# Four-layer fused graph network in raw Bass: the hand-off that frees adjacency ring slots for the next column block

A Trainium2 kernel in raw Bass, reviewed for correctness before it was run.

## The reference

~~~python
import numpy as np
import jax
import jax.numpy as jnp
def _softmax(x, axis=-1):
    return jax.nn.softmax(x, axis=axis)
def _gelu(x):
    return jax.nn.gelu(x, approximate=True)
def _silu(x):
    return jax.nn.silu(x)
def _sigmoid(x):
    return jax.nn.sigmoid(x)
def _layernorm(x, axis=-1, eps=1e-05):
    m = jnp.mean(x, axis=axis, keepdims=True)
    v = jnp.var(x, axis=axis, keepdims=True)
    return (x - m) / jnp.sqrt(v + eps)
def _scatter_add(tgt, idx, src, axis=0):
    return tgt.at[idx].add(src)
def _segment_sum(src, seg, n):
    return jax.ops.segment_sum(src, seg, n)
kernel_name = 'mk_adj_preln_d4_adj_r2_681554'
def setup_inputs(seed: int=0):
    np.random.seed(seed)
    _w = jnp.asarray
    def _rec_inputs():
        import jax
        import jax.numpy as jnp
        _gk = jax.random.key(seed)
        x = -0.000929 + 1 * jax.random.normal(jax.random.fold_in(_gk, 1), (4096, 128), jnp.float32)
        _w = (1.0 + jnp.arange(4096, dtype=jnp.float32)) ** (-0.5)
        _w = _w / _w.mean()
        _pij = jnp.clip(0.000976562 * _w[:, None] * _w[None, :], 0.0, 1.0)
        _a = jax.random.uniform(jax.random.fold_in(_gk, 2), (4096, 4096)) < _pij
        _a = jnp.logical_or(_a, jnp.eye(4096, dtype=bool))
        _af = _a.astype(jnp.float32)
        _af = _af * jax.random.uniform(jax.random.fold_in(_gk, 3), (4096, 4096), jnp.float32, 0.05, 1)
        adj = _af
        return (x, adj)
    x, adj = _rec_inputs()
    def _L0_gnn_setup():
        import jax, jax.numpy as jnp
        import numpy as np
        N = 4096
        F_IN = 128
        F_OUT = 128
        key = jax.random.key(seed)
        k1, k2, k3, k4, k5 = jax.random.split(key, 5)
        x = jax.random.normal(k1, (N, F_IN), dtype=jnp.float32)
        adj = jax.random.uniform(k2, (N, N), dtype=jnp.float32)
        kernel = jax.random.normal(k3, (F_IN, F_OUT), dtype=jnp.float32) * 0.05
        bias = jax.random.normal(k4, (F_OUT,), dtype=jnp.float32) * 0.05
        beta = jax.random.uniform(k5, (N,), dtype=jnp.float32)
        return {'x': x, 'adj': adj, 'kernel': kernel, 'bias': bias, 'beta': beta}
    _L0_gnn_all = _L0_gnn_setup()
    _L0_gnn_in = {k: v for k, v in _L0_gnn_all.items() if k in ('kernel', 'bias', 'beta')}
    del _L0_gnn_all
    def _L1_gnn_setup():
        import jax, jax.numpy as jnp
        import numpy as np
        N = 5000
        D = 128
        DENSITY = 0.003
        key = jax.random.key(seed)
        k1, k2, k3 = jax.random.split(key, 3)
        inputs = jax.random.normal(k1, (N, D), dtype=jnp.float32)
        u = jax.random.uniform(k2, (N, N), dtype=jnp.float32)
        adj = jnp.where(u < DENSITY, u * (1.0 / DENSITY), 0.0) + jnp.eye(N, dtype=jnp.float32)
        H_v = jax.random.normal(k3, (D, 1), dtype=jnp.float32) * 0.1
        return {'inputs': inputs, 'adj': adj, 'H_v': H_v}
    _L1_gnn_all = _L1_gnn_setup()
    _L1_gnn_in = {k: v for k, v in _L1_gnn_all.items() if k in ('H_v',)}
    del _L1_gnn_all
    def _L2_gnn_setup():
        import jax, jax.numpy as jnp
        import numpy as np
        IN_DIM = 128
        OUT_DIM = 128
        N = 8192
        key = jax.random.key(seed)
        k_x, k_adj, k_w, k_b = jax.random.split(key, 4)
        x = jax.random.normal(k_x, (N, IN_DIM), dtype=jnp.float32)
        adj = jax.random.uniform(k_adj, (N, N), dtype=jnp.float32)
        bound = 1.0 / np.sqrt(2 * IN_DIM)
        W = jax.random.uniform(k_w, (OUT_DIM, 2 * IN_DIM), dtype=jnp.float32, minval=-bound, maxval=bound)
        b = jax.random.uniform(k_b, (OUT_DIM,), dtype=jnp.float32, minval=-bound, maxval=bound)
        return {'x': x, 'adj': adj, 'W': W, 'b': b}
    _L2_gnn_all = _L2_gnn_setup()
    _L2_gnn_in = {k: v for k, v in _L2_gnn_all.items() if k in ('W', 'b')}
    del _L2_gnn_all
    def _L3_gnn_setup():
        import jax, jax.numpy as jnp
        import numpy as np
        N, IN, H, C = (2048, 128, 4, 32)
        HC = H * C
        EDGE_P = 0.008
        def _linear_params(key, fan_in, fan_out, bias=True):
            k1, k2 = jax.random.split(key)
            lim = 1.0 / np.sqrt(fan_in)
            W = jax.random.uniform(k1, (fan_in, fan_out), jnp.float32, -lim, lim)
            if not bias:
                return W
            b = jax.random.uniform(k2, (fan_out,), jnp.float32, -lim, lim)
            return (W, b)
        def _transformer_conv(x, adj, Wq, bq, Wk, bk, Wv, bv, Ws, bs, Wb):
            n = x.shape[0]
            q = (x @ Wq + bq).reshape(n, H, C)
            k = (x @ Wk + bk).reshape(n, H, C)
            v = (x @ Wv + bv).reshape(n, H, C)
            attn = jnp.einsum('nhc,mhc->hnm', q, k) / np.float32(np.sqrt(C))
            mask = adj == 0.0
            neg = jnp.where(mask[None], -jnp.inf, attn)
            m = jnp.max(neg, axis=-1, keepdims=True)
            all_inf = jnp.isneginf(m)
            e = jnp.where(mask[None], 0.0, jnp.exp(neg - jnp.where(all_inf, 0.0, m)))
            denom = jnp.sum(e, axis=-1, keepdims=True)
            alpha = e / jnp.where(denom == 0.0, 1.0, denom)
            out = jnp.einsum('hnm,mhc->hnc', alpha, v)
            out = jnp.transpose(out, (1, 2, 0)).reshape(n, C * H)
            x_r = x @ Ws + bs
            beta = jax.nn.sigmoid(jnp.concatenate([out, x_r, out - x_r], axis=-1) @ Wb)
            return beta * x_r + (1.0 - beta) * out
        key = jax.random.key(seed)
        ks = jax.random.split(key, 7)
        x = jax.random.normal(ks[0], (N, IN), jnp.float32)
        adj = (jax.random.uniform(ks[1], (N, N)) < EDGE_P).astype(jnp.float32)
        Wq, bq = _linear_params(ks[2], IN, HC)
        Wk, bk = _linear_params(ks[3], IN, HC)
        Wv, bv = _linear_params(ks[4], IN, HC)
        Ws, bs = _linear_params(ks[5], IN, HC)
        Wb = _linear_params(ks[6], 3 * HC, 1, bias=False)
        return dict(x=x, adj=adj, Wq=Wq, bq=bq, Wk=Wk, bk=bk, Wv=Wv, bv=bv, Ws=Ws, bs=bs, Wb=Wb)
    _L3_gnn_all = _L3_gnn_setup()
    _L3_gnn_in = {k: v for k, v in _L3_gnn_all.items() if k in ('Wq', 'bq', 'Wk', 'bk', 'Wv', 'bv', 'Ws', 'bs', 'Wb')}
    del _L3_gnn_all
    return {'x': x, 'adj': adj, 'L0_gnn_kernel': _L0_gnn_in['kernel'], 'L0_gnn_bias': _L0_gnn_in['bias'], 'L0_gnn_beta': _L0_gnn_in['beta'], 'L1_gnn_H_v': _L1_gnn_in['H_v'], 'L2_gnn_W': _L2_gnn_in['W'], 'L2_gnn_b': _L2_gnn_in['b'], 'L3_gnn_Wq': _L3_gnn_in['Wq'], 'L3_gnn_bq': _L3_gnn_in['bq'], 'L3_gnn_Wk': _L3_gnn_in['Wk'], 'L3_gnn_bk': _L3_gnn_in['bk'], 'L3_gnn_Wv': _L3_gnn_in['Wv'], 'L3_gnn_bv': _L3_gnn_in['bv'], 'L3_gnn_Ws': _L3_gnn_in['Ws'], 'L3_gnn_bs': _L3_gnn_in['bs'], 'L3_gnn_Wb': _L3_gnn_in['Wb']}
def reference(x, adj, L0_gnn_kernel, L0_gnn_bias, L0_gnn_beta, L1_gnn_H_v, L2_gnn_W, L2_gnn_b, L3_gnn_Wq, L3_gnn_bq, L3_gnn_Wk, L3_gnn_bk, L3_gnn_Wv, L3_gnn_bv, L3_gnn_Ws, L3_gnn_bs, L3_gnn_Wb):
    import jax
    import jax.numpy as jnp
    def _L0_gnn_ref(x, adj, kernel, bias, beta):
        import jax, jax.numpy as jnp
        import numpy as np
        N = 4096
        F_IN = 128
        F_OUT = 128
        inv_deg = 1.0 / (jnp.sum(adj, axis=1) + beta)
        agg = adj @ x + beta[:, None] * x
        out = inv_deg[:, None] * agg @ kernel + bias
        return out
    def _L1_gnn_ref(inputs, adj, H_v):
        import jax, jax.numpy as jnp
        import numpy as np
        N = 5000
        D = 128
        DENSITY = 0.003
        score = jnp.squeeze(inputs @ H_v, axis=-1)
        mask = adj != 0.0
        logits = jnp.where(mask, adj * score[None, :], -1e+30)
        weights = jax.nn.softmax(logits, axis=-1)
        output = weights @ inputs
        return output
    def _L2_gnn_ref(x, adj, W, b):
        import jax, jax.numpy as jnp
        import numpy as np
        IN_DIM = 128
        OUT_DIM = 128
        N = 8192
        h_N = jnp.matmul(adj, x)
        h_cat = jnp.concatenate([x, h_N], axis=-1)
        out = jnp.maximum(jnp.einsum('nd,od->no', h_cat, W) + b, 0.0)
        return out
    def _L3_gnn_ref(x, adj, Wq, bq, Wk, bk, Wv, bv, Ws, bs, Wb):
        import jax, jax.numpy as jnp
        import numpy as np
        N, IN, H, C = (2048, 128, 4, 32)
        HC = H * C
        EDGE_P = 0.008
        def _linear_params(key, fan_in, fan_out, bias=True):
            k1, k2 = jax.random.split(key)
            lim = 1.0 / np.sqrt(fan_in)
            W = jax.random.uniform(k1, (fan_in, fan_out), jnp.float32, -lim, lim)
            if not bias:
                return W
            b = jax.random.uniform(k2, (fan_out,), jnp.float32, -lim, lim)
            return (W, b)
        def _transformer_conv(x, adj, Wq, bq, Wk, bk, Wv, bv, Ws, bs, Wb):
            n = x.shape[0]
            q = (x @ Wq + bq).reshape(n, H, C)
            k = (x @ Wk + bk).reshape(n, H, C)
            v = (x @ Wv + bv).reshape(n, H, C)
            attn = jnp.einsum('nhc,mhc->hnm', q, k) / np.float32(np.sqrt(C))
            mask = adj == 0.0
            neg = jnp.where(mask[None], -jnp.inf, attn)
            m = jnp.max(neg, axis=-1, keepdims=True)
            all_inf = jnp.isneginf(m)
            e = jnp.where(mask[None], 0.0, jnp.exp(neg - jnp.where(all_inf, 0.0, m)))
            denom = jnp.sum(e, axis=-1, keepdims=True)
            alpha = e / jnp.where(denom == 0.0, 1.0, denom)
            out = jnp.einsum('hnm,mhc->hnc', alpha, v)
            out = jnp.transpose(out, (1, 2, 0)).reshape(n, C * H)
            x_r = x @ Ws + bs
            beta = jax.nn.sigmoid(jnp.concatenate([out, x_r, out - x_r], axis=-1) @ Wb)
            return beta * x_r + (1.0 - beta) * out
        return _transformer_conv(x, adj, Wq, bq, Wk, bk, Wv, bv, Ws, bs, Wb)
    h = jnp.maximum(_layernorm(x, axis=-1), 0.0)
    x = x + _L0_gnn_ref(h, adj, L0_gnn_kernel, L0_gnn_bias, L0_gnn_beta)
    h = jnp.maximum(_layernorm(x, axis=-1), 0.0)
    x = x + _L1_gnn_ref(h, adj, L1_gnn_H_v)
    h = jnp.maximum(_layernorm(x, axis=-1), 0.0)
    x = x + _L2_gnn_ref(h, adj, L2_gnn_W, L2_gnn_b)
    h = jnp.maximum(_layernorm(x, axis=-1), 0.0)
    x = x + _L3_gnn_ref(h, adj, L3_gnn_Wq, L3_gnn_bq, L3_gnn_Wk, L3_gnn_bk, L3_gnn_Wv, L3_gnn_bv, L3_gnn_Ws, L3_gnn_bs, L3_gnn_Wb)
    return x
_drawn_inputs = setup_inputs
def setup_inputs(seed=0):
    import zlib
    import numpy as np
    out = dict(_drawn_inputs(seed))
    spreads = {}
    factors = {'L2_gnn_b': 3.331,
     'L3_gnn_Wq': 8.0,
     'L3_gnn_bq': 24.098,
     'L3_gnn_Wk': 8.0,
     'L3_gnn_bk': 64.0,
     'L3_gnn_bv': 3.605,
     'L3_gnn_bs': 3.023}
    for name, (base, spread) in spreads.items():
        noise = np.random.default_rng([zlib.crc32(name.encode()), seed]).standard_normal(out[name].shape)
        drawn = base * np.exp(spread * noise) if base else spread * noise
        out[name] = jnp.asarray(drawn.astype(out[name].dtype))
    for name, factor in factors.items():
        out[name] = (out[name] * factor).astype(out[name].dtype)
    return out
~~~

## The kernel before

This version deadlocked:

~~~text
DeadlockException: Deadlock detected!
simulate(): machine quiescent with 38 timeline(s) still parked — deadlock:
  core 0 I-105: parked on SemWait { wait: SyncWait { sync_type: semaphore, id: 154, ant_name: Some("slot_used0_3"), wait_mode: sem_ge_reg, wait_value: None, wait_reg: Some("SP_SP_stream_fori_72_i_snap_75") }, receive_overhead_ns: 0 }
  core 0 I-1100: parked on SemWait { wait: SyncWait { sync_type: semaphore, id: 146, ant_name: Some("slot_full0_3"), wait_mode: sem_ge_reg, wait_value: None, wait_reg: Some("DVE_tmp_1090") }, receive_overhead_ns: 7 }
  core 0 I-1102: parked on DeviceAcquire { device: Engine { engine: DVE, component: WAIT_STAGE }, role: OTHER, parts: DeviceParts { mask: 65535, mode: 0 } }
  core 0 I-1989: parked on DeviceAcquire { device: Engine { engine: PE, component: WAIT_STAGE }, role: OTHER, parts: DeviceParts { mask: 65535, mode: 0 } }
  core 0 I-1989: parked on SemWait { wait: SyncWait { sync_type: semaphore, id: 146, ant_name: Some("slot_full0_3"), wait_mode: sem_ge_reg, wait_value: None, wait_reg: Some("PE_tmp_1959") }, receive_overhead_ns: 29 }
  core 0 I-1990: parked on DeviceAcquire { device: Engine { engine: PE, component: WAIT_STAGE }, role: OTHER, parts: DeviceParts { mask: 65535, mode: 0 } }
  core 0 I-1991: parked on DeviceAcquire { device: Engine { engine: PE, component: WAIT_STAGE }, role: OTHER, parts: DeviceParts { mask: 65535, mode: 0 } }
[cut]
~~~

~~~python
from contextlib import ExitStack
import numpy as np
import concourse.bass as bass
from concourse import mybir
F32 = mybir.dt.float32
BF16 = mybir.dt.bfloat16
ALU = mybir.AluOpType
ACT = mybir.ActivationFunctionType
AX = mybir.AxisListType
P = 128
N = 4096
T = N // P
NB = 8
BW = N // NB
TB = BW // P
NQ = 4
MQ = T // NQ
H = 4
C = P // H
PW = 2 * P
NP = N // PW
EPS = 1e-5
NEG = -1e30
SCALE = float(np.float32(1.0) / np.float32(np.sqrt(C)))
def build(nc, x, adj, adj_blocks, k0, b0, beta, hv, w2, b2, wq, bq, wkvs, bkvs, wb, out, kv_table):
    ctx = ExitStack()
    with ctx:
        def sb(name, shape, dt=F32):
            return ctx.enter_context(nc.sbuf_tensor(name, shape, dt))
        def sem(name):
            return ctx.enter_context(nc.semaphore(name))
        x_sb = sb("x_sb", [P, T, P])
        h_sb = sb("h_sb", [P, T, P])
        stats = sb("stats", [P, T, 6])
        rstd = sb("rstd", [P, T])
        nmean = sb("nmean", [P, T])
        lnw = sb("lnw", [P, 4, T])
        ident = sb("ident", [P, P])
        ones = sb("ones", [P, P])
        zeros = sb("zeros", [P, P])
        k0_sb = sb("k0_sb", [P, P])
        w2_sb = sb("w2_sb", [P, 2, P])
        hv_sb = sb("hv_sb", [P, 1])
        hvb = sb("hvb", [P, P])
        b0_bc = sb("b0_bc", [P, P])
        b2_bc = sb("b2_bc", [P, P])
        beta_sb = sb("beta_sb", [P, T])
        wq_sb = sb("wq_sb", [P, P])
        bq_sb = sb("bq_sb", [P, 1])
        wkvs_sb = sb("wkvs_sb", [P, 3 * P])
        bkvs_bc = sb("bkvs_bc", [P, 3 * P])
        wb_bc = sb("wb_bc", [P, 3 * P])
        hmask = sb("hmask", [P, H])
        h_t = sb("h_t", [P, 2, P])
        hT = sb("hT", [P, 2, P])
        aggT = sb("aggT", [P, BW])
        work = sb("work", [P, 30 * 1024])
        ring = work[:, 0:4 * 4096].rearrange("p (q m n) -> p q m n", q=NQ, m=MQ)
        selfterm = work[:, 16384:20480].rearrange("p (t f) -> p t f", t=T)
        degp = work[:, 20480:22528].rearrange("p (q n) -> p q n", q=NQ)
        upd = work[:, 22528:23040].rearrange("p (t f) -> p t f", t=TB)
        upd2 = work[:, 23040:23552].rearrange("p (t f) -> p t f", t=TB)
        inv = work[:, 23552:23556]
        rows = work[:, 0:8192].rearrange("p (b m) -> p b m", b=2)
        logit = work[:, 8192:16384].rearrange("p (b m) -> p b m", b=2)
        neg = work[:, 16384:18432].bitcast(BF16)
        score = work[:, 18432:22528]
        probT = work[:, 22528:23552].rearrange("p (b c n) -> p b c n", b=2, c=4)
        mx = work[:, 23552:23554]
        nmx = work[:, 23554:23556]
        den = work[:, 23556:23558]
        rden = work[:, 23558:23560]
        S = work[:, 0:16384].rearrange("p (j h m) -> p j h m", j=NP, h=H)
        vstore = work[:, 16384:20480].rearrange("p (j c f) -> p j c f", j=NP, c=2)
        qT = work[:, 20480:24576]
        kvg = work[:, 24576:25088].rearrange("p (c f) -> p c f", c=2)
        mrow = work[:, 25088:25344]
        mneg = work[:, 25344:25600]
        kT = work[:, 25600:25856]
        qz = work[:, 25856:26368].rearrange("p (h n) -> p h n", h=H)
        e = work[:, 26368:27392].rearrange("p (h m) -> p h m", h=H)
        eT = work[:, 27392:28416].rearrange("p (c h n) -> p c h n", c=2, h=H)
        vs = work[:, 28416:28672].rearrange("p (c f) -> p c f", c=2)
        kvrow = work[:, 28672:29184].rearrange("p (b f) -> p b f", b=2)
        outT = work[:, 29184:29312]
        o = work[:, 29312:29440]
        dif = work[:, 29440:29568]
        junk = work[:, 29568:29696]
        fin = work[:, 29696:29824]
        sm = work[:, 29824:29952]
        xr = h_sb
        ps = ctx.enter_context(nc.psum_tensor("ps", [P, 8, 512], F32))
        ld = sem("ld")
        cst = sem("cst")
        chain = sem("chain")
        block = ctx.enter_context(nc.Block())
        stat_done = [sem(f"stat_done{k}") for k in range(4)]
        ln_ready = [sem(f"ln_ready{k}") for k in range(4)]
        var_ready = [sem(f"var_ready{k}") for k in range(4)]
        std_ready = [sem(f"std_ready{k}") for k in range(4)]
        ht_ready = [sem(f"ht_ready{k}") for k in range(4)]
        ht_copied = [sem(f"ht_copied{k}") for k in range(4)]
        tr_done = [sem(f"tr_done{k}") for k in range(4)]
        hT_ready = [sem(f"hT_ready{k}") for k in range(4)]
        proj_done = [sem(f"proj_done{k}") for k in range(4)]
        post_done = [sem(f"post_done{k}") for k in range(4)]
        slot_full = {k: [sem(f"slot_full{k}_{q}") for q in range(NQ)] for k in (0, 2)}
        slot_used = {k: [sem(f"slot_used{k}_{q}") for q in range(NQ)] for k in (0, 2)}
        slot_summed = [sem(f"slot_summed{q}") for q in range(NQ)]
        agg_done = {k: sem(f"agg_done{k}") for k in (0, 2)}
        agg_out = {k: sem(f"agg_out{k}") for k in (0, 2)}
        up_done = {k: sem(f"up_done{k}") for k in (0, 2)}
        up_used = {k: sem(f"up_used{k}") for k in (0, 2)}
        deg_done = sem("deg_done")
        row_full = [sem("row_full0"), sem("row_full1")]
        prod_ready = sem("prod_ready")
        neg_ready = sem("neg_ready")
        lg_ready = sem("lg_ready")
        e_ready = sem("e_ready")
        pT_done = sem("pT_done")
        pT_out = sem("pT_out")
        pv_grp = sem("pv_grp")
        pv_tile = sem("pv_tile")
        pv_used = sem("pv_used")
        kv_stored = [sem("kv_stored0"), sem("kv_stored1")]
        qz_ready = sem("qz_ready")
        g_full = sem("g_full")
        kT_done = sem("kT_done")
        kT_out = sem("kT_out")
        v_kept = sem("v_kept")
        m_used = sem("m_used")
        s_done = sem("s_done")
        s_out = sem("s_out")
        max_ready = sem("max_ready")
        ex_ready = sem("ex_ready")
        sum_used = sem("sum_used")
        eT_done = sem("eT_done")
        eT_act = sem("eT_act")
        eT_dve = sem("eT_dve")
        vs_ready = sem("vs_ready")
        pv3_pair = sem("pv3_pair")
        pv3_tile = sem("pv3_tile")
        oT_out = sem("oT_out")
        o_done = sem("o_done")
        o_used = sem("o_used")
        z_ready = sem("z_ready")
        ez_ready = sem("ez_ready")
        fin_ready = sem("fin_ready")
        fin_out = sem("fin_out")
        link_ln = [sem(f"link_ln{k}") for k in range(4)]
        link_x = sem("link_x")
        link_up = {k: sem(f"link_up{k}") for k in (0, 2)}
        link_1 = sem("link_1")
        link_1f = sem("link_1f")
        link_3a = sem("link_3a")
        link_3s = sem("link_3s")
        link_3e = sem("link_3e")
        hvb_ready = sem("hvb_ready")
        NLD = 16
        def wait(eng, s, value):
            if isinstance(value, int) and value <= 0:
                return
            eng.wait_ge(s, value)
        def settle(eng):
            eng.nop(nofuse=True)
        def each_tile(eng, body, n=T):
            body(0, 0)
            body(1, 1)
            with eng.Fori(1, n // 2) as i:
                body(2 * i, 0)
                body(2 * i + 1, 1)
        class Link:
            def __init__(self, dve, s, per, turn=0):
                self.dve, self.s, self.per, self.base, self.n = dve, s, per, per * turn, 0
            def __call__(self, ins):
                self.n += 1
                assert self.n <= self.per
                ins.then_inc(self.s, 1)
                self.dve.wait_ge(self.s, self.base + self.n)
                settle(self.dve)
            def end(self):
                assert self.n == self.per, self.n
        @block.sync
        def _(sp):
            sp.dma_start(x_sb[:, :, :], x.rearrange("(t p) f -> p t f", p=P)).then_inc(ld, 16)
            for dst, src in ((k0_sb[:, :], k0), (w2_sb[:, :, :], w2.rearrange("(a f) o -> f a o", a=2)),
                             (hv_sb[:, :], hv), (beta_sb[:, :], beta.rearrange("(t p) -> p t", p=P)),
                             (wq_sb[:, :], wq), (bq_sb[:, :], bq.rearrange("(p a) -> p a", a=1)),
                             (b0_bc[:, :], b0.rearrange("(a f) -> a f", a=1).to_broadcast([P, P])),
                             (b2_bc[:, :], b2.rearrange("(a f) -> a f", a=1).to_broadcast([P, P])),
                             (wb_bc[:, :], wb.rearrange("f a -> a f").to_broadcast([P, 3 * P]))):
                with nc.allow_non_contiguous_dma(reason="small constants"):
                    sp.dma_start(dst, src).then_inc(ld, 16)
            for j, (w, b) in enumerate(zip(wkvs, bkvs)):
                sp.dma_start(wkvs_sb[:, j * P:(j + 1) * P], w).then_inc(ld, 16)
                sp.dma_start(bkvs_bc[:, j * P:(j + 1) * P],
                             b.rearrange("(a f) -> a f", a=1).to_broadcast([P, P])).then_inc(ld, 16)
            def stream(k):
                for q in range(NQ):
                    if k == 2:
                        sp.wait_ge(pv_used, T)
                    sp.dma_start(ring[:, q, :, :], adj_blocks[q, :, :]
                                 .rearrange("p (m n) -> p m n", m=MQ)).then_inc(slot_full[k][q], 16)
                with sp.Fori(1, NB) as nb:
                    for q in range(NQ):
                        sp.wait_ge(slot_used[k][q], nb)
                        if k == 0:
                            sp.wait_ge(slot_summed[q], nb)
                        sp.dma_start(ring[:, q, :, :], adj_blocks[bass.ds(nb * NQ + q, 1), :, :]
                                     .rearrange("a p (m n) -> p (a m) n", m=MQ)).then_inc(slot_full[k][q], 16)
            stream(0)
            sp.wait_ge(up_used[0], NB)
            for b in range(2):
                sp.dma_start(rows[:, b, :], adj[b * P:(b + 1) * P, :]).then_inc(row_full[b], 16)
            with sp.Fori(1, T // 2) as i:
                for b in range(2):
                    sp.wait_ge(prod_ready, 2 * i + b - 1)
                    sp.wait_ge(neg_ready, 2 * i + b - 1)
                    sp.dma_start(rows[:, b, :], adj[bass.ds((2 * i + b) * P, P), :]).then_inc(row_full[b], 16)
            stream(2)
            with sp.Fori(0, T // 2) as i:
                for b in range(2):
                    sp.wait_ge(post_done[3], 2 * i + b + 1)
                    sp.dma_start(kv_table[bass.ds((2 * i + b) * P, P), :], kvrow[:, b, :]).then_inc(kv_stored[b], 16)
            for b in range(2):
                sp.wait_ge(kv_stored[b], 16 * (T // 2))
            def load_pairs(t):
                with sp.Fori(0, NP) as j:
                    g = t * NP + j
                    sp.wait_ge(kT_done, g)
                    sp.wait_ge(v_kept, g)
                    sp.wait_ge(m_used, g)
                    sp.dma_start(kvg[:, :, :], kv_table[bass.ds(j * PW, PW), :]
                                 .rearrange("(c p) f -> p c f", p=P)).then_inc(g_full, 16)
                    sp.dma_start(mrow[:, :], adj[bass.ds(t * P, P), bass.ds(j * PW, PW)]).then_inc(g_full, 16)
            def store(t):
                sp.wait_ge(fin_ready, t + 1)
                sp.dma_start(out[bass.ds(t * P, P), :], x_sb[:, t, :]).then_inc(fin_out, 16)
            load_pairs(0)
            with sp.Fori(1, T) as t:
                load_pairs(t)
                store(t - 1)
            store(T - 1)
            sp.wait_ge(fin_out, 16 * T)
        @block.gpsimd
        def _(pool):
            nc.gpsimd.memset(ident[:, :], 0.0).then_inc(cst, 1)
            nc.gpsimd.memset(ones[:, :], 1.0).then_inc(cst, 1)
            nc.gpsimd.memset(zeros[:, :], 0.0).then_inc(cst, 1)
            nc.gpsimd.memset(hmask[:, :], 1.0).then_inc(cst, 1)
            pool.wait_ge(cst, 4)
            nc.gpsimd.affine_select(out=ident[:, :], in_=ident[:, :], compare_op=ALU.not_equal, fill=1.0,
                                    base=0, pattern=[[-1, P]], channel_multiplier=1).then_inc(cst, 1)
            nc.gpsimd.affine_select(out=hmask[:, :], in_=hmask[:, :], compare_op=ALU.is_ge, fill=0.0,
                                    base=0, pattern=[[-C, H]], channel_multiplier=1).then_inc(cst, 1)
            pool.wait_ge(cst, 6)
            nc.gpsimd.affine_select(out=hmask[:, :], in_=hmask[:, :], compare_op=ALU.is_ge, fill=0.0,
                                    base=C - 1, pattern=[[C, H]], channel_multiplier=-1).then_inc(cst, 1)
            pool.wait_ge(post_done[1], T)
            def product(t, b):
                pool.wait_ge(row_full[b], 16 * ((t - b) // 2 + 1) if isinstance(t, int) else 8 * (t - b) + 16)
                wait(pool, pT_done, 8 * (t - 1))
                nc.gpsimd.tensor_tensor(logit[:, b, :], rows[:, b, :], score[:, :], ALU.mult).then_inc(prod_ready, 1)
            each_tile(pool, product)
            with pool.Fori(0, T) as t:
                with pool.Fori(0, NP) as j:
                    g = t * NP + j
                    pool.wait_ge(g_full, 32 * g + 32)
                    nc.gpsimd.tensor_copy(vstore[:, bass.ds(j, 1), :, :].rearrange("p a c f -> p (a c) f"),
                                          kvg[:, :, P:2 * P]).then_inc(v_kept, 1)
                pool.wait_ge(v_kept, t * NP + NP)
                settle(pool)
                with pool.Fori(0, NP) as j:
                    g = t * NP + j
                    pool.wait_ge(pv3_pair, g)
                    nc.gpsimd.tensor_copy(vs[:, :, :], vstore[:, bass.ds(j, 1), :, :]
                                          .rearrange("p a c f -> p (a c) f")).then_inc(vs_ready, 1)
        @block.scalar
        def _(act):
            def normalise(k):
                act.wait_ge(var_ready[k], 1)
                nc.scalar.activation(lnw[:, 3, :], lnw[:, 2, :], ACT.Sqrt).then_inc(std_ready[k], 1)
                act.wait_ge(ln_ready[k], 1)
                def relu(t, b):
                    wait(act, tr_done[k], t - 1)
                    if k < 3:
                        wait(act, ht_copied[k], t - 1)
                    nc.scalar.activation(h_t[:, b, :], x_sb[:, t, :], ACT.Relu, bias=nmean[:, bass.ds(t, 1)],
                                         scale=rstd[:, bass.ds(t, 1)]).then_inc(ht_ready[k], 1)
                each_tile(act, relu)
            def aggregate(k):
                with act.Fori(0, NB) as nb:
                    act.wait_ge(agg_done[k], nb + 1)
                    act.wait_ge(up_done[k], nb)
                    nc.scalar.activation(aggT[:, :], ps[:, 0, :], ACT.Copy).then_inc(agg_out[k], 1)
            normalise(0)
            aggregate(0)
            normalise(1)
            def exps(t, b):
                act.wait_ge(lg_ready, t + 1)
                wait(act, pv_used, t - 1)
                nc.scalar.activation(logit[:, b, :], logit[:, b, :], ACT.Exp, bias=nmx[:, b:b + 1],
                                     accum_out=den[:, b:b + 1]).then_inc(e_ready, 1)
            def turn(t, lo, hi):
                for n in range(lo, hi):
                    act.wait_ge(pT_done, 8 * t + n + 1)
                    wait(act, pv_grp, 8 * t + n - 1)
                    nc.scalar.activation(probT[:, n % 2, :, :], ps[:, n % 2, :]
                                         .rearrange("p (c n) -> p c n", c=4), ACT.Copy).then_inc(pT_out, 1)
            def layer1(t, b):
                turn(t, 0, 4)
                exps(t + 1, 1 - b)
                turn(t, 4, 8)
            exps(0, 0)
            layer1(0, 0)
            layer1(1, 1)
            with act.Fori(1, T // 2 - 1) as i:
                layer1(2 * i, 0)
                layer1(2 * i + 1, 1)
            layer1(T - 2, 0)
            turn(T - 1, 0, 8)
            normalise(2)
            aggregate(2)
            normalise(3)
            with act.Fori(0, T) as t:
                with act.Fori(0, NP) as j:
                    g = t * NP + j
                    act.wait_ge(kT_done, g + 1)
                    act.wait_ge(s_done, 2 * g)
                    nc.scalar.activation(kT[:, :], ps[:, 0, 0:PW], ACT.Copy).then_inc(kT_out, 1)
                act.wait_ge(max_ready, t + 1)
                with act.Fori(0, NP) as j:
                    g = t * NP + j
                    act.wait_ge(eT_done, 2 * g)
                    act.wait_ge(sum_used, g)
                    for h in range(H):
                        ins = nc.scalar.activation(e[:, h, :], S[:, bass.ds(j, 1), h, :].rearrange("p a m -> p (a m)"),
                                                   ACT.Exp, bias=sm[:, 8 + h:9 + h], scale=SCALE,
                                                   accum_out=sm[:, 16 + h:17 + h])
                    ins.then_inc(ex_ready, 1)
                    act.wait_ge(eT_done, 2 * g + 1)
                    act.wait_ge(pv3_pair, g)
                    nc.scalar.activation(eT[:, 0, :, :], ps[:, 3, :].rearrange("p (h n) -> p h n", h=H),
                                         ACT.Copy).then_inc(eT_act, 1)
                act.wait_ge(pv3_tile, t + 1)
                act.wait_ge(o_done, t)
                nc.scalar.activation(outT[:, :], ps[:, 5, 0:P], ACT.Copy).then_inc(oT_out, 1)
                act.wait_ge(z_ready, t + 1)
                nc.scalar.activation(sm[:, 41:42], sm[:, 40:41], ACT.Exp, scale=-1.0).then_inc(ez_ready, 1)
        @block.vector
        def _(dve):
            dve.wait_ge(ld, 16 * NLD)
            dve.wait_ge(cst, 7)
            nc.vector.tensor_scalar(hvb[:, :], ones[:, :], hv_sb[:, 0:1], None, ALU.mult).then_inc(hvb_ready, 1)
            def row_stats(k, nb):
                for j in range(TB):
                    ins = nc.vector.bn_stats(stats[:, TB * nb + j, :], x_sb[:, TB * nb + j, :])
                ins.then_inc(stat_done[k], 1)
            def moments(k, count):
                dve.wait_ge(stat_done[k], count)
                link = Link(dve, link_ln[k], 8)
                a, d, v, sd = (lnw[:, n, :] for n in range(4))
                me, mo, ve, vo = (stats[:, :, n] for n in (1, 4, 2, 5))
                link(nc.vector.tensor_tensor(d, me, mo, ALU.subtract))
                link(nc.vector.tensor_tensor(a, ve, vo, ALU.add))
                link(nc.vector.tensor_tensor(d, d, d, ALU.mult))
                link(nc.vector.tensor_scalar(a, a, 1.0 / P, EPS, ALU.mult, ALU.add))
                link(nc.vector.scalar_tensor_tensor(v, d, 0.25, a, ALU.mult, ALU.add))
                nc.vector.tensor_tensor(a, me, mo, ALU.add).then_inc(var_ready[k], 1)
                dve.wait_ge(var_ready[k], 1)
                dve.wait_ge(std_ready[k], 1)
                link(nc.vector.reciprocal(rstd[:, :], sd))
                link(nc.vector.scalar_tensor_tensor(nmean[:, :], a, -0.5, rstd[:, :], ALU.mult, ALU.mult))
                link(nc.vector.tensor_copy(lnw[:, 1, :], rstd[:, :]))
                link.end()
                nc.vector.tensor_copy(lnw[:, 0, :], nmean[:, :]).then_inc(ln_ready[k], 1)
            def node_terms(k):
                def tile(t, b):
                    dve.wait_ge(ht_ready[k], t + 1)
                    if k < 3:
                        nc.vector.tensor_copy(h_sb[:, t, :], h_t[:, b, :]).then_inc(ht_copied[k], 1)
                    dve.wait_ge(tr_done[k], t + 1)
                    wait(dve, proj_done[k], t - 1)
                    nc.vector.tensor_copy(hT[:, b, :], ps[:, b, 0:P]).then_inc(hT_ready[k], 1)
                    dve.wait_ge(proj_done[k], t + 1)
                    got = ps[:, 2 + b, 0:P]
                    if k == 0:
                        ins = nc.vector.tensor_scalar(selfterm[:, t, :], got, beta_sb[:, bass.ds(t, 1)], None, ALU.mult)
                    elif k == 1:
                        ins = nc.vector.tensor_copy(score[:, bass.ds(t * P, P)], got)
                    elif k == 2:
                        ins = nc.vector.tensor_tensor(selfterm[:, t, :], got, b2_bc[:, :], ALU.add)
                    else:
                        if not isinstance(t, int):
                            dve.wait_ge(kv_stored[b], 8 * (t - b))
                        nc.vector.tensor_tensor(kvrow[:, b, :], ps[:, 2 + b, 0:2 * P], bkvs_bc[:, 0:2 * P], ALU.add)
                        nc.vector.tensor_tensor(xr[:, t, :], ps[:, 2 + b, 2 * P:3 * P], bkvs_bc[:, 2 * P:3 * P], ALU.add)
                        ins = nc.vector.tensor_scalar(qT[:, bass.ds(t * P, P)], ps[:, 4 + b, 0:P], bq_sb[:, 0:1],
                                                      None, ALU.add)
                    ins.then_inc(post_done[k], 1)
                each_tile(dve, tile)
            def update(k):
                with dve.Fori(0, NB) as nb:
                    link = Link(dve, link_up[k], 5 if k == 0 else 2, nb)
                    xs = x_sb[:, bass.ds(nb * TB, TB), :]
                    own = selfterm[:, bass.ds(nb * TB, TB), :]
                    got = ps[:, 1, :].rearrange("p (t f) -> p t f", t=TB)
                    if k == 0:
                        for q in range(NQ):
                            dve.wait_ge(slot_full[k][q], 16 * nb + 16)
                            if q == 0:
                                dve.wait_ge(deg_done, nb)
                            nc.vector.tensor_reduce(degp[:, q, :], ring[:, q, :, :].rearrange("p m n -> p n m"),
                                                    AX.X, ALU.add).then_inc(slot_summed[q], 1)
                        dve.wait_ge(deg_done, nb + 1)
                        link(nc.vector.tensor_tensor(inv, ps[:, 6, 0:TB], beta_sb[:, bass.ds(nb * TB, TB)], ALU.add))
                        link(nc.vector.reciprocal(inv, inv))
                        dve.wait_ge(up_done[k], nb + 1)
                        nc.vector.tensor_tensor(upd, got, own, ALU.add).then_inc(up_used[k], 1)
                        dve.wait_ge(up_used[k], nb + 1)
                        link(nc.vector.tensor_tensor(upd2, upd, inv.rearrange("p (t a) -> p t a", a=1)
                                                     .to_broadcast([P, TB, P]), ALU.mult))
                        link(nc.vector.tensor_tensor(upd, upd2, b0_bc[:, :].rearrange("p (a f) -> p a f", a=1)
                                                     .to_broadcast([P, TB, P]), ALU.add))
                        link(nc.vector.tensor_tensor(xs, upd, xs, ALU.add))
                    else:
                        dve.wait_ge(up_done[k], nb + 1)
                        nc.vector.tensor_tensor(upd, got, own, ALU.add).then_inc(up_used[k], 1)
                        dve.wait_ge(up_used[k], nb + 1)
                        link(nc.vector.tensor_scalar(upd2, upd, 0.0, None, ALU.max))
                        link(nc.vector.tensor_tensor(xs, upd2, xs, ALU.add))
                    link.end()
                    row_stats(k + 1, nb)
            with dve.Fori(0, NB) as nb:
                row_stats(0, nb)
            moments(0, NB)
            node_terms(0)
            update(0)
            moments(1, NB)
            node_terms(1)
            def mask_and_max(t, b):
                dve.wait_ge(row_full[b], 16 * (t // 2) + 16 if isinstance(t, int) else 8 * (t - b) + 16)
                nc.vector.tensor_scalar(neg, rows[:, b, :], 0.0, NEG, ALU.is_equal, ALU.mult).then_inc(neg_ready, 1)
                dve.wait_ge(neg_ready, t + 1)
                dve.wait_ge(prod_ready, t + 1)
                wait(dve, e_ready, t - 1)
                settle(dve)
                link = Link(dve, link_1, 1, t)
                link(nc.vector.tensor_tensor_reduce(out=logit[:, b, :], in0=logit[:, b, :], in1=neg, scale=1.0,
                                                    scalar=-3.0e38, op0=ALU.add, op1=ALU.max,
                                                    accum_out=mx[:, b:b + 1]))
                link.end()
                nc.vector.tensor_scalar(nmx[:, b:b + 1], mx[:, b:b + 1], -1.0, None, ALU.mult).then_inc(lg_ready, 1)
            def mean_and_add(t, b):
                link = Link(dve, link_1f, 2, t)
                dve.wait_ge(e_ready, t + 1)
                link(nc.vector.reciprocal(rden[:, b:b + 1], den[:, b:b + 1]))
                dve.wait_ge(pv_grp, 8 * t + 8)
                link(nc.vector.scalar_tensor_tensor(upd2[:, 0, :], ps[:, 4 + b, 0:P], rden[:, b:b + 1],
                                                    x_sb[:, t, :], ALU.mult, ALU.add))
                link.end()
                nc.vector.tensor_copy(x_sb[:, t, :], upd2[:, 0, :]).then_inc(pv_used, 1)
                nc.vector.bn_stats(stats[:, t, :], upd2[:, 0, :]).then_inc(stat_done[2], 1)
            mask_and_max(0, 0)
            mask_and_max(1, 1)
            mean_and_add(0, 0)
            with dve.Fori(1, T // 2) as i:
                mask_and_max(2 * i, 0)
                mean_and_add(2 * i - 1, 1)
                mask_and_max(2 * i + 1, 1)
                mean_and_add(2 * i, 0)
            mean_and_add(T - 1, 1)
            moments(2, T)
            node_terms(2)
            update(2)
            moments(3, NB)
            node_terms(3)
            pmax, rmax, nmax, part, total = (sm[:, 4 * n:4 * n + 4] for n in range(5))
            some, rl = sm[:, 20:24], sm[:, 24:28]
            z = [sm[:, 38:39], sm[:, 39:40], sm[:, 40:41]]
            ez, nb_ = sm[:, 41:42], sm[:, 42:43]
            with dve.Fori(0, T) as t:
                link = Link(dve, link_3s, 14, t)
                nc.vector.memset(rmax, -3.0e38)
                nc.vector.memset(total, 0.0)
                nc.vector.tensor_tensor(qz[:, :, :], qT[:, bass.ds(t * P, P)].rearrange("p (a n) -> p a n", a=1)
                                        .to_broadcast([P, H, P]), hmask[:, :].rearrange("p (h a) -> p h a", a=1)
                                        .to_broadcast([P, H, P]), ALU.mult).then_inc(qz_ready, 1)
                dve.wait_ge(qz_ready, t + 1)
                settle(dve)
                with dve.Fori(0, NP) as j:
                    g = t * NP + j
                    step = Link(dve, link_3a, 2, g)
                    dve.wait_ge(g_full, 32 * g + 32)
                    nc.vector.tensor_scalar(mneg[:, :], mrow[:, :], 0.0, NEG, ALU.is_equal, ALU.mult).then_inc(m_used, 1)
                    dve.wait_ge(m_used, g + 1)
                    for f in range(2):
                        dve.wait_ge(s_done, 2 * g + f + 1)
                        nc.vector.tensor_tensor(S[:, bass.ds(j, 1), 2 * f:2 * f + 2, :].rearrange("p a h m -> p (a h) m"),
                                                ps[:, 1 + f, :].rearrange("p (h m) -> p h m", h=2),
                                                mneg[:, :].rearrange("p (a m) -> p a m", a=1).to_broadcast([P, 2, PW]),
                                                ALU.add).then_inc(s_out, 1)
                    dve.wait_ge(s_out, 2 * g + 2)
                    settle(dve)
                    step(nc.vector.tensor_reduce(pmax, S[:, bass.ds(j, 1), :, :].rearrange("p a h m -> p (a h) m"),
                                                 AX.X, ALU.max))
                    step(nc.vector.tensor_tensor(rmax, rmax, pmax, ALU.max))
                    step.end()
                nc.vector.tensor_scalar(nmax, rmax, -SCALE, None, ALU.mult).then_inc(max_ready, 1)
                link(nc.vector.tensor_scalar(some, rmax, 0.5 * NEG, None, ALU.is_gt))
                with dve.Fori(0, NP) as j:
                    g = t * NP + j
                    dve.wait_ge(ex_ready, g + 1)
                    nc.vector.tensor_tensor(total, total, part, ALU.add).then_inc(sum_used, 1)
                    dve.wait_ge(eT_done, 2 * g + 2)
                    dve.wait_ge(pv3_pair, g)
                    nc.vector.tensor_copy(eT[:, 1, :, :], ps[:, 4, :].rearrange("p (h n) -> p h n", h=H)).then_inc(eT_dve, 1)
                dve.wait_ge(sum_used, t * NP + NP)
                link(nc.vector.reciprocal(rl, total))
                link(nc.vector.tensor_tensor(rl, rl, some, ALU.mult))
                link(nc.vector.tensor_copy(fin[:, :], xr[:, t, :]))
                dve.wait_ge(o_done, t + 1)
                nc.vector.tensor_tensor(o[:, :].rearrange("p (c h) -> p h c", h=H),
                                        ps[:, 6, 0:P].rearrange("p (h c) -> p h c", h=H),
                                        rl.rearrange("p (h a) -> p h a", a=1).to_broadcast([P, H, C]),
                                        ALU.mult).then_inc(o_used, 1)
                dve.wait_ge(o_used, t + 1)
                link(nc.vector.tensor_tensor(dif[:, :], o[:, :], fin[:, :], ALU.subtract))
                for n, v in enumerate((o, fin, dif)):
                    ins = nc.vector.tensor_tensor_reduce(out=junk[:, :], in0=v[:, :], in1=wb_bc[:, n * P:(n + 1) * P],
                                                         scale=1.0, scalar=z[n - 1] if n else 0.0, op0=ALU.mult,
                                                         op1=ALU.add, accum_out=z[n])
                    if n < 2:
                        link(ins)
                ins.then_inc(z_ready, 1)
                dve.wait_ge(ez_ready, t + 1)
                link(nc.vector.tensor_scalar(ez, ez, -1.0, -1.0, ALU.mult, ALU.add))
                link(nc.vector.reciprocal(nb_, ez))
                link(nc.vector.scalar_tensor_tensor(junk[:, :], dif[:, :], nb_, o[:, :], ALU.mult, ALU.add))
                link(nc.vector.tensor_copy(fin[:, :], x_sb[:, t, :]))
                link(nc.vector.tensor_tensor(fin[:, :], fin[:, :], junk[:, :], ALU.add))
                link(nc.vector.tensor_copy(x_sb[:, t, :], fin[:, :]))
                link(nc.vector.memset(junk[:, 0:1], 0.0))
                link.end()
                nc.vector.memset(junk[:, 0:1], 0.0).then_inc(fin_ready, 1)
        @block.tensor
        def _(pe):
            mm = nc.tensor.matmul
            pe.wait_ge(cst, 7)
            pe.wait_ge(ld, 16 * NLD)
            pe.wait_ge(hvb_ready, 1)
            def project(k):
                def tile(t, b):
                    pe.wait_ge(ht_ready[k], t + 1)
                    wait(pe, hT_ready[k], t - 1)
                    nc.tensor.transpose(ps[:, b, 0:P], h_t[:, b, :], ident[:, :]).then_inc(tr_done[k], 1)
                    pe.wait_ge(hT_ready[k], t + 1)
                    wait(pe, post_done[k], t - 1)
                    got = ps[:, 2 + b, 0:P]
                    if k == 0:
                        ins = mm(got, hT[:, b, :], k0_sb[:, :], start=True, stop=True)
                    elif k == 1:
                        ins = mm(got, hvb[:, :], hT[:, b, :], start=True, stop=True)
                    elif k == 2:
                        ins = mm(got, hT[:, b, :], w2_sb[:, 0, :], start=True, stop=True)
                    else:
                        mm(ps[:, 2 + b, 0:3 * P], hT[:, b, :], wkvs_sb[:, :], start=True, stop=True)
                        ins = mm(ps[:, 4 + b, 0:P], wq_sb[:, :], hT[:, b, :], start=True, stop=True)
                    ins.then_inc(proj_done[k], 1)
                each_tile(pe, tile)
            def aggregate(k):
                pe.wait_ge(ht_copied[k], T)
                pe.wait_ge(post_done[k], T)
                with pe.Fori(0, NB) as nb:
                    pe.wait_ge(agg_out[k], nb)
                    for q in range(NQ):
                        pe.wait_ge(slot_full[k][q], 16 * nb + 16)
                        for m in range(MQ):
                            ins = mm(ps[:, 0, :], h_sb[:, q * MQ + m, :], ring[:, q, m, :],
                                     start=(q + m == 0), stop=(q * MQ + m == T - 1))
                        if q < NQ - 1:
                            ins.then_inc(slot_used[k][q], 1)
                    ins.then_inc(agg_done[k], 1)
                    pe.wait_ge(up_used[k], nb)
                    if k == 0:
                        for q in range(NQ):
                            pe.wait_ge(slot_summed[q], nb + 1)
                        for j in range(TB):
                            for q in range(NQ):
                                ins = mm(ps[:, 6, j:j + 1], degp[:, q, j * P:(j + 1) * P], ones[:, 0:1],
                                         start=(q == 0), stop=(q == NQ - 1))
                        ins.then_inc(deg_done, 1)
                    pe.wait_ge(agg_out[k], nb + 1)
                    for j in range(TB):
                        ins = mm(ps[:, 1, j * P:(j + 1) * P], aggT[:, j * P:(j + 1) * P],
                                 k0_sb[:, :] if k == 0 else w2_sb[:, 1, :], start=True, stop=True)
                    ins.then_inc(up_done[k], 1)
            project(0)
            aggregate(0)
            project(1)
            def transposes(t, b, n):
                if n == 0:
                    pe.wait_ge(e_ready, t + 1)
                wait(pe, pT_out, 8 * t + n - 1)
                for c in range(4):
                    m = 4 * n + c
                    ins = nc.tensor.transpose(ps[:, n % 2, c * P:(c + 1) * P], logit[:, b, m * P:(m + 1) * P], ident[:, :])
                ins.then_inc(pT_done, 1)
            def weighted(t, b, n):
                if n == 0:
                    wait(pe, pv_used, t - 1)
                pe.wait_ge(pT_out, 8 * t + n + 1)
                for c in range(4):
                    m = 4 * n + c
                    ins = mm(ps[:, 4 + b, 0:P], probT[:, n % 2, c, :], h_sb[:, m, :], start=(m == 0), stop=(m == T - 1))
                ins.then_inc(pv_grp, 1)
            def layer1(t, b):
                transposes(t, b, 0)
                for n in range(8):
                    if n < 7:
                        transposes(t, b, n + 1)
                    weighted(t, b, n)
            pe.wait_ge(ht_copied[1], T)
            pe.wait_ge(post_done[1], T)
            each_tile(pe, layer1)
            project(2)
            aggregate(2)
            project(3)
            with pe.Fori(0, T) as t:
                pe.wait_ge(qz_ready, t + 1)
                settle(pe)
                with pe.Fori(0, NP) as j:
                    g = t * NP + j
                    pe.wait_ge(g_full, 32 * g + 32)
                    pe.wait_ge(kT_out, g)
                    for c in range(2):
                        ins = nc.tensor.transpose(ps[:, 0, c * P:(c + 1) * P], kvg[:, c, 0:P], ident[:, :])
                    ins.then_inc(kT_done, 1)
                    pe.wait_ge(kT_out, g + 1)
                    pe.wait_ge(s_out, 2 * g)
                    for f in range(2):
                        for u in range(2):
                            ins = mm(ps[:, 1 + f, u * PW:(u + 1) * PW], qz[:, 2 * f + u, :], kT[:, :], start=True, stop=True)
                        ins.then_inc(s_done, 1)
                pe.wait_ge(oT_out, t)
                mm(ps[:, 5, 0:P], zeros[:, :], ident[:, :], start=True, stop=False)
                with pe.Fori(0, NP) as j:
                    g = t * NP + j
                    pe.wait_ge(ex_ready, g + 1)
                    for c, s in enumerate((eT_act, eT_dve)):
                        pe.wait_ge(s, g)
                        for h in range(H):
                            ins = nc.tensor.transpose(ps[:, 3 + c, h * P:(h + 1) * P], e[:, h, c * P:(c + 1) * P], ident[:, :])
                        ins.then_inc(eT_done, 1)
                    pe.wait_ge(vs_ready, g + 1)
                    for c, s in enumerate((eT_act, eT_dve)):
                        pe.wait_ge(s, g + 1)
                        for h in range(H):
                            ins = mm(ps[C * h:C * h + C, 5, 0:P], vs[:, c, C * h:C * h + C], eT[:, c, h, :],
                                     start=False, stop=False, skip_group_check=True)
                    ins.then_inc(pv3_pair, 1)
                mm(ps[:, 5, 0:P], zeros[:, :], ident[:, :], start=False, stop=True).then_inc(pv3_tile, 1)
                pe.wait_ge(oT_out, t + 1)
                pe.wait_ge(o_used, t)
                nc.tensor.transpose(ps[:, 6, 0:P], outT[:, :], ident[:, :]).then_inc(o_done, 1)
def kernel(**inputs):
    import concourse.bacc as bacc
    from concourse.bass_utils import run_bass_kernel_spmd
    i = {n: np.asarray(v) for n, v in inputs.items()}
    blocks = np.ascontiguousarray(i["adj"].reshape(NB, BW, NQ, MQ, P).transpose(0, 2, 4, 3, 1)).reshape(NB * NQ, P, MQ * BW)
    arrays = {
        "x": i["x"], "adj": i["adj"], "adj_blocks": blocks,
        "k0": i["L0_gnn_kernel"], "b0": i["L0_gnn_bias"], "beta": i["L0_gnn_beta"],
        "hv": i["L1_gnn_H_v"], "w2": np.ascontiguousarray(i["L2_gnn_W"].T), "b2": i["L2_gnn_b"],
        "wq": i["L3_gnn_Wq"], "bq": i["L3_gnn_bq"], "wk": i["L3_gnn_Wk"], "bk": i["L3_gnn_bk"],
        "wv": i["L3_gnn_Wv"], "bv": i["L3_gnn_bv"], "ws": i["L3_gnn_Ws"], "bs": i["L3_gnn_bs"],
        "wb": i["L3_gnn_Wb"],
    }
    nc = bacc.Bacc("TRN2", target_bir_lowering=False, num_devices=1)
    a = {n: nc.dram_tensor("in_" + n, v.shape, mybir.dt.from_np(v.dtype), kind="ExternalInput").ap()
         for n, v in arrays.items()}
    out = nc.dram_tensor("out_x", (N, P), F32, kind="ExternalOutput").ap()
    kv_table = nc.dram_tensor("kv_table", (N, 2 * P), F32, kind="Internal").ap()
    build(nc, a["x"], a["adj"], a["adj_blocks"], a["k0"], a["b0"], a["beta"], a["hv"], a["w2"], a["b2"],
          a["wq"], a["bq"], (a["wk"], a["wv"], a["ws"]), (a["bk"], a["bv"], a["bs"]), a["wb"], out, kv_table)
    r = run_bass_kernel_spmd(nc, [{"in_" + n: np.ascontiguousarray(v) for n, v in arrays.items()}], core_ids=[0])
    return r.results[0]["out_x"]
~~~

## The change

The kernel runs four pre-normalised graph layers on 4096 nodes in one program, with hand-written semaphores between the five engines and one shared `work` buffer carved into per-layer views. In layers 0 and 2 the adjacency matrix streams through a ring of four slots, and the sync engine refills a slot once its readers have released it. The last matmul of a block already signals `agg_done[k]`, so the refill of the fourth slot now waits on that semaphore. The first three slots keep their own `slot_used` semaphores.

~~~diff
--- before.py
+++ after.py
@@ -202,9 +202,9 @@
                     sp.dma_start(ring[:, q, :, :], adj_blocks[q, :, :]
                                  .rearrange("p (m n) -> p m n", m=MQ)).then_inc(slot_full[k][q], 16)
                 with sp.Fori(1, NB) as nb:
                     for q in range(NQ):
-                        sp.wait_ge(slot_used[k][q], nb)
+                        sp.wait_ge(slot_used[k][q] if q < NQ - 1 else agg_done[k], nb)
                         if k == 0:
                             sp.wait_ge(slot_summed[q], nb)
                         sp.dma_start(ring[:, q, :, :], adj_blocks[bass.ds(nb * NQ + q, 1), :, :]
                                      .rearrange("a p (m n) -> p (a m) n", m=MQ)).then_inc(slot_full[k][q], 16)
~~~

## The check

The check is the build for the chip, then a run in the instruction-level simulator with its race detector on. The run must end, and the outputs must be finite and agree with the reference within bounds. The ways it can end:

A. it passes
B. a data race: two accesses to the same memory (SBUF, PSUM or DRAM) that nothing orders, a PSUM bank conflict among them
C. a semaphore race: a wait that different increments can meet, or an increment or clear that is not ordered with a wait and can change what the wait sees
D. deadlock or hang: instructions wait on each other for ever, whether the build finds the cycle, the simulator stops, or the run times out
E. NaN or inf turns up in an output or on the way
F. wrong values: finite, but they differ from the reference by more than the check allows
G. a read of memory that was never written or still holds another tile's data, or an access out of bounds
H. the build refuses the kernel: no space, an operand or instruction that the hardware rules do not allow, or a check of the builder such as low-precision accumulation
I. the chip stops the program with an error

## The review, before the run

**The changed wait.** In `aggregate`, only `q < NQ - 1` increments `slot_used[k][q]`. The fourth quarter's last matmul carries `ins.then_inc(agg_done[k], 1)`. SP at trip nb now needs `agg_done[k] >= nb`, which PE reaches in trip nb-1, after its last read of slot 3. For k = 0, `slot_summed[3] >= nb` also covers the DVE read. The counts match for nb = 1..7, and PE never needs a later slot to reach that increment. The old deadlock is gone for both streams.

**Layers 0 and 2, safe.**
- `ld`: 16 DMAs, waited only as the total of 256.
- `ps[:, 0]` is guarded by `agg_out`, `ps[:, 1]` and `ps[:, 6]` by `up_used`, `aggT` by `up_done`, and `degp` by `deg_done`.
- Link counts are 8 in `moments`, and 5 and 2 in `update`, as declared.
- The host transpose to [nb, q, p, m, n] agrees with the ring indexing.
- The layer-2 refill of the ring waits for `pv_used >= T`, after all readers of `rows` and `logit`.

**Layer 1, handshakes that hold.**
- The `rows` reload waits for `prod_ready` and `neg_ready` at t-1.
- `logit[b]` is rewritten after `pT_done >= 8(t-1)`.
- PSUM banks 0/1 alternate under `pT_out`, and banks 4/5 under `pv_used`.
- Following `exps`, `turn`, `mask_and_max` and `mean_and_add` through tiles 0 to 4 shows no wait cycle.

**Layer 1, overlapping views of `work`.** `probT = work[:, 22528:23552]` has two halves, so `probT[:, 1]` occupies 23040:23552. `upd2 = work[:, 23040:23552]` is the same range. That is harmless in `update`, which runs in other layers. However, `mean_and_add` in layer 1 also uses `upd2[:, 0, :]`, columns 23040:23168, which is exactly `probT[:, 1, 0, :]`.

For tile 0, DVE writes `upd2[:, 0, :]` after `dve.wait_ge(pv_grp, 8 * t + 8)`, that is `pv_grp >= 8`. It then reads it back in `tensor_copy` and `bn_stats`.

For tile 1, n = 1, ACT writes `probT[:, 1]` after `pT_done >= 10` and `pv_grp >= 8`. Neither wait involves DVE's use of `upd2`. The only ACT wait that orders it is `pv_used` in `exps(2)`, which ACT issues after `turn(1, 0, 4)`. That is after the n = 1 and n = 3 writes, and even `pv_used` does not cover the later `bn_stats` read.

PE has the same exposure. `weighted(1, b, 1)` reads `probT[:, 1]` on `pT_out` alone, and the DVE wait `pv_used >= t - 1` is vacuous at t = 1. DVE can overwrite a probability chunk, or ACT can overwrite the sum before DVE copies it into `x_sb`. Nothing orders the pair, and the same overlap recurs at each tile with a successor. This place deserves the least trust.

**Layer 3.**
- The `g_full`, `kT`, `S`, `eT` and `vs` handshakes balance, and the 14 links match.
- KV stores complete before the table is read.
- A second fault lies here. `part` is `sm[:, 12:16]`, while the activations use `accum_out=sm[:, 16 + h:17 + h]`, which is `total`.
- Nothing writes `part`, and no other view covers those columns, so `total + part` reads never-written memory and gives NaN.
- The ACT and DVE accesses to `total` are ordered by `max_ready`, `ex_ready` and `sum_used`, so that is a value fault. It is reached only after layer 1.

**Build.** Instructions, shapes and space are unchanged from a version that already built and simulated into layer 0.

The layer-1 overlap comes first in execution and needs no particular timing for a detector that follows ordering. The NaN would be reported first only if races are collected at the end of the run.

Chances: A 1%, B 80%, C 2%, D 2%, E 7%, F 2%, G 5%, H 1%, I 0%.

Forecast: B.

## The result

The version failed with a data race.

~~~text
RaceCondition: Single-core race (core 0)
WRITE(work) without proper synchronization with prior op READ(work) which is DVE instruction #369, but this WRITE is only synchronized with DVE instructions through #365.
Prior Instruction I-1327 : DVE BNStats out=[dt.float32@stats_set:[[192, 128], [1, 6]]] in=[dt.float32@work_set+23040:[[30720, 128], [1, 128]]]  update:S[stat_done2]++1
Current Instruction I-540 : ACT Activation wait:S[pv_grp]>=8 out=[dt.float32@work_set+23040:[[30720, 128], [1, 512]]] in=[dt.float32@ps_set+512:[[4096, 128], [1, 512]], 0, 1, 0] func=ActivationFunctionType.Copy  update:S[pT_out]++1
~~~

## The repair

A later version passed the same check. Against the failing version:

~~~diff
--- before.py
+++ after.py
@@ -70,6 +70,7 @@
         nmx = work[:, 23554:23556]
         den = work[:, 23556:23558]
         rden = work[:, 23558:23560]
+        xnew = work[:, 23680:23808]
         S = work[:, 0:16384].rearrange("p (j h m) -> p j h m", j=NP, h=H)
         vstore = work[:, 16384:20480].rearrange("p (j c f) -> p j c f", j=NP, c=2)
         qT = work[:, 20480:24576]
@@ -336,7 +337,7 @@
                     for h in range(H):
                         ins = nc.scalar.activation(e[:, h, :], S[:, bass.ds(j, 1), h, :].rearrange("p a m -> p (a m)"),
                                                    ACT.Exp, bias=sm[:, 8 + h:9 + h], scale=SCALE,
-                                                   accum_out=sm[:, 16 + h:17 + h])
+                                                   accum_out=sm[:, 12 + h:13 + h])
                     ins.then_inc(ex_ready, 1)
                     act.wait_ge(eT_done, 2 * g + 1)
                     act.wait_ge(pv3_pair, g)
@@ -456,11 +457,11 @@
                 dve.wait_ge(e_ready, t + 1)
                 link(nc.vector.reciprocal(rden[:, b:b + 1], den[:, b:b + 1]))
                 dve.wait_ge(pv_grp, 8 * t + 8)
-                link(nc.vector.scalar_tensor_tensor(upd2[:, 0, :], ps[:, 4 + b, 0:P], rden[:, b:b + 1],
+                link(nc.vector.scalar_tensor_tensor(xnew, ps[:, 4 + b, 0:P], rden[:, b:b + 1],
                                                     x_sb[:, t, :], ALU.mult, ALU.add))
                 link.end()
-                nc.vector.tensor_copy(x_sb[:, t, :], upd2[:, 0, :]).then_inc(pv_used, 1)
-                nc.vector.bn_stats(stats[:, t, :], upd2[:, 0, :]).then_inc(stat_done[2], 1)
+                nc.vector.tensor_copy(x_sb[:, t, :], xnew).then_inc(pv_used, 1)
+                nc.vector.bn_stats(stats[:, t, :], xnew).then_inc(stat_done[2], 1)
             mask_and_max(0, 0)
             mask_and_max(1, 1)
             mean_and_add(0, 0)
~~~

## Which parts matter

Each of these was run through the same check:

- only the part of the repair at lines 73 to 73 (from `S = work[:, 0:16384].rearrange("p (j h m) -> p j h m", j=NP, h=H)`) of the failing version: failed with a data race, as before
- only the part of the repair at lines 339 to 339 (from `accum_out=sm[:, 16 + h:17 + h])`) of the failing version: failed with a data race, as before
- the repair without its part at lines 339 to 339 (from `accum_out=sm[:, 16 + h:17 + h])`) of the failing version: read memory that it had not written, or went out of bounds ("RuntimeError: Attempt to read data for sbuf tensor work (id: 31) accessed memory that's uninitialized")
- the repair without its part at lines 459 to 463 (from `link(nc.vector.scalar_tensor_tensor(upd2[:, 0, :], ps[:, 4 + b, 0:P], `) of the failing version: failed with a data race, as before

## Why

**The fault.** In layer 1 two views of `work` share columns while both are live:

- `probT = work[:, 22528:23552]` has two halves of 512 columns, so `probT[:, 1]` is 23040:23552.
- `upd2 = work[:, 23040:23552]` is the same range, and `mean_and_add` uses `upd2[:, 0, :]`, columns 23040:23168.

DVE writes `upd2[:, 0, :]`, copies it to `x_sb`, and reads it again with `bn_stats`. ACT writes `probT[:, n % 2, :, :]` in `turn`. No wait orders DVE's use in one tile against ACT's n = 1 and n = 3 writes in the next tile.

**How the message comes about.** The prior read is a BNStats at `work_set+23040` that increments `stat_done2`. Its output is at offset 0 of `stats`, so it belongs to `mean_and_add(0, 0)`.

The current write is an ACT copy from `ps_set+512`, bank 1, to `work_set+23040`, 512 wide, with wait `pv_grp >= 8`. In `turn` that wait is `8 * t + n - 1`, and 8 with odd n means t = 1, n = 1. DVE waits in tile 0 for `pv_grp` at `8 * t + 8`, also 8. One PE increment therefore meets both `pv_grp` waits. ACT also needs `pT_done >= 10`, which PE reaches two transpose groups later, without waiting for this DVE work.

ACT's last wait on DVE before this write is `lg_ready >= 2` in `exps(1, 1)`, signalled by the last instruction of `mask_and_max(1, 1)`. Four DVE datapath instructions follow it: reciprocal, `scalar_tensor_tensor`, `tensor_copy`, `bn_stats`. If the tool numbers only those, they are #366 to #369, which agrees with "#365" and "#369"; the numbering rule itself is an inference. ACT's next waits on DVE, `lg_ready` and `pv_used` in `exps(2, 0)`, come after `turn(1, 0, 4)`, too late.

The message names one pair. By the same count the `scalar_tensor_tensor` write and the `tensor_copy` read are unordered with the ACT write too.

**What the change had to do with it.** The diff touches only SP's wait for the fourth ring slot. It let the run pass the first stream and reach layer 1, where the overlap already stood in the earlier text. The changed line stays in the version that passed.

**The repair.** `xnew = work[:, 23680:23808]` lies past `probT` (ends at 23552) and `rden` (ends at 23560), so no layer-1 view covers it. Layer 3's `qT` does, but DVE writes `qT` only in `node_terms(3)`, after layer 1 and after its own wait for `stat_done[2]` in `moments(2, T)`. The new definition and the uses in `mean_and_add` work together:

- The definition alone still raced, since nothing used it.
- The repair without the `mean_and_add` part still raced.
- The repair without the `accum_out` line stopped at an uninitialised read instead, with no race reported before it.

This is a cure, not a silenced check: the scratch of `mean_and_add` and `probT` no longer share bytes.

**The second fault.** The `accum_out` line has nothing to do with the race; alone it left the race in place. It is still needed. `part` is `sm[:, 12:16]`, but the exponentials accumulated into `sm[:, 16 + h:17 + h]`, which is `total`. Nothing wrote `part`, and `total + part` read it. Without that line the repaired kernel fails with an uninitialised read of `work`. That message names no instruction, but restoring this one line makes the check pass.

**Not settled.** An alternative, such as an ACT wait on `stat_done[2]` before each `turn` copy into `probT[:, 1]`, was not run. Nothing shows which side would finish first in real time.

## On a chip

The race can do harm on a chip: ACT could overwrite the sum before DVE has copied it into `x_sb` or taken its statistics, or DVE could write over probabilities that PE has yet to read. This rests on the code's missing wait and on the Trainium skill's "Trainium Architecture — The Big Picture", which says the engines run in parallel and unsynchronised access to shared memory is a real hazard. Whether the timing would actually strike is not shown.

## The review in hindsight

The forecast was right, and so was the place. The deciding step was working the views out in columns: "columns 23040:23168, which is exactly `probT[:, 1, 0, :]`". It then showed that ACT's waits at tile 1, n = 1 (`pT_done >= 10`, `pv_grp >= 8`) say nothing about DVE's use of `upd2`. The tool printed that pair, with `bn_stats` as the reader.

One statement is inaccurate. "The only ACT wait that orders it is `pv_used` in `exps(2)`" overlooks `act.wait_ge(lg_ready, t + 1)` in the same `exps`. At tile 2 that needs `lg_ready >= 3`, signalled in `mask_and_max(2, 0)`, which DVE issues after tile 0's `bn_stats`. The conclusion stands, because `exps(2)` still comes after the n = 1 write.

The review also found the `part`/`total` mix-up and placed it after the race. The partial runs confirm both the fault and the order. It expected NaN there; the tool refused the read as uninitialised instead.

## What to carry to other kernels

When one large buffer is carved into named views per phase, write down the column range of every view that a phase really uses, borrowed scratch from another phase included, and intersect the ranges. For each overlap in which either side writes, look for a wait, direct or through other engines, by the later user on the earlier user's last access, reads and writes alike; that both wait on the same increment of a third engine does not by itself order one against the other. A change that clears a deadlock can expose later code that the check had not reached, so review the phases behind the blockage as new code: here two independent faults waited there.
